# A change to a kernel

A Trainium2 kernel in raw Bass. Each change is traced through the code before it is run; then its result is given, and at the end why.

## The inputs

From the reference program:

~~~python
kernel_name = 'mk_audio_tower_d1_tok_aud1d1024_r4_793f22'
~~~

The reference program's inputs, by name, type and shape:

~~~text
x: float32 [16, 4000]
L0_tok_W_h: float32 [512, 32]
L0_tok_b_h: float32 [512]
L0_tok_W_o: float32 [256, 512]
L0_tok_b_o: float32 [256]
L0_tok_W_r: float32 [256, 32]
L0_tok_b_r: float32 [256]
L0_attn_W_dq: float32 [256, 64]
L0_attn_W_uq: float32 [64, 256]
L0_attn_W_dkv: float32 [256, 64]
L0_attn_W_uk: float32 [64, 256]
L0_attn_W_uv: float32 [64, 256]
L0_attn_W_o: float32 [256, 256]
L0_ffn_router_w: float32 [256, 8]
L0_ffn_router_b: float32 [8]
L0_ffn_w1: float32 [8, 256, 1024]
L0_ffn_b1: float32 [8, 1024]
L0_ffn_w2: float32 [8, 1024, 256]
L0_ffn_b2: float32 [8, 256]
~~~

## The kernel

This version passes the check below. Parts that the changes do not touch are left out, as marked.

~~~python
from contextlib import ExitStack
import concourse.bass as bass
from concourse import mybir
F32 = mybir.dt.float32
F32R = mybir.dt.float32r
BF16 = mybir.dt.bfloat16
I32 = mybir.dt.int32
U32 = mybir.dt.uint32
ALU = mybir.AluOpType
ACT = mybir.ActivationFunctionType
AX = mybir.AxisListType
B, L = 16, 4000
PATCH = 16
S = L // PATCH
TT = S // 2
NT = B * S // TT
NTOK = B * S
D = 256
DC = D // 128
I = 512
# ... lines 21 to 24 left out
E, F, TOPK = 8, 1024, 2
# ... lines 26 to 30 left out
KX = XT_TERMS + 3
ROWS = 256
# ... lines 33 to 37 left out
def build(nc, x, W_h, b_h, tW_o, b_o, W_r, b_r, W_dq, W_uq, W_dkv, W_uk, W_uv, aW_o,
          router_w, router_b, w1, b1, w2, b2, out):
    with ExitStack() as ctx:
# ... lines 41 to 46 left out
        ps = ctx.enter_context(nc.psum_tensor("ps", [128, 8, 512], F32))
# ... lines 48 to 52 left out
        count = sb("count", [128, E], F32)
# ... lines 54 to 58 left out
def tokenizer(env, ctx):
    nc, ps, ident, identb = env["nc"], env["ps"], env["ident"], env["identb"]
# ... lines 61 to 64 left out
    with ExitStack() as own:
# ... lines 66 to 101 left out
        with nc.Block() as block:
# ... lines 103 to 135 left out
            def _(dve):
                dve.memset(xst[:, :, XT_TERMS:KX], 1.0)
                dve.wait_ge(w_in, 80)
                dve.tensor_reduce(bsum[:, :], win[:, :, PATCH:2 * PATCH], AX.X, ALU.add)
                dve.drain()
                dve.tensor_tensor(bsum[:, :], bsum[:, :], bin_[:, :], ALU.add)
                dve.drain()
                dve.tensor_tensor(bsum[:, IC:NJ], bsum[:, IC:NJ], bout[:, :], ALU.add)
# ... lines 144 to 160 left out
            def _(pe):
                pe.wait_ge(ident_ready, 2)
                pe.wait_ge(won_in, 16)
                for k in range(2):
                    for q in range(4):
                        c, n = 2 * k + q // 2, q % 2
                        mm = pe.transpose(ps[:, 5 + k, q * 128:(q + 1) * 128],
                                          won[:, n, c * 128:(c + 1) * 128], ident[:, :])
                    mm.then_inc(won_ps, 1)
                pe.wait_ge(wst_ready, 1)
                for c in range(NJ):
                    mm = pe.transpose(ps[0:KX, 4, :].bitcast(BF16)[:, c * 128:(c + 1) * 128],
                                      wst[:, c, :], identb[:, :])
                mm.then_inc(wt_ps, 1)
                pe.wait_ge(xst_ready, 1)
                for t in range(NT):
                    mm = pe.transpose(ps[0:KX, t // 8, :].bitcast(BF16)[:, (t % 8) * 128:(t % 8) * 128 + TT],
                                      xst[:, t, :], identb[0:TT, 0:TT])
                    if t % 8 == 7:
                        mm.then_inc(xt_ps, 1)
# ... lines 181 to 185 left out
        with nc.Block() as block:
            @block.sync
            def _(sp):
# ... lines 189 to 195 left out
                def pair(e, first, last):
                    for u in range(2):
                        if not last:
# ... lines 199 to 242 left out
                pair(0, True)
                with dve.Fori(1, E) as e:
                    pair(e, False)
            @block.tensor
            def _(pe):
                def pair(e, first):
                    for u in range(2):
                        for c in range(IC):
                            mm = pe.matmul(ps[:, 2 * u + c // 2, (c % 2) * S:(c % 2 + 1) * S],
                                           wt[:, c * 128:(c + 1) * 128],
                                           xt[:, bass.ds((2 * e + u) * S, S)], start=True, stop=True)
                        mm.then_inc(hid_ps, 1)
                    for u in range(2):
                        if not first:
                            pe.wait_ge(h_ready, 2 * e + u - 1)
                        for t in range(2):
                            o = ps[0:TT, 4 + u, t * D:(t + 1) * D]
                            pe.matmul(o, xt[:, bass.ds((2 * e + u) * S + t * TT, TT)],
                                      wt[:, IC * 128:NJ * 128], start=True, stop=False)
                            if t == 0:
                                pe.wait_ge(hid_ready, 2 * e + u + 1)
                            for c in range(IC):
                                mm = pe.matmul(o, hid[u][:, c, t * TT:(t + 1) * TT], wot[:, c, :],
                                               start=False, stop=c == IC - 1)
                        mm.then_inc(h_ps, 1)
                        pe.nop().then_inc(hid_used, 1)
                pair(0, True)
                with pe.Fori(1, E) as e:
                    pair(e, False)
def attention(env):
    nc, ps, ident, identb, sem = env["nc"], env["ps"], env["ident"], env["identb"], env["sem"]
    W_dq, W_uq, W_dkv, W_uk, W_uv, aW_o = (env[k] for k in ("W_dq", "W_uq", "W_dkv", "W_uk", "W_uv", "aW_o"))
    router_w, router_b, acc, rows = (env[k] for k in ("router_w", "router_b", "acc", "rows"))
    count, region0 = env["count"], env["region0"]
    HALF = TT + 1
# ... lines 278 to 283 stand in the diff
            return own.enter_context(nc.sbuf_tensor(name, shape, dt))
        wd = sb("wd", [128, DC, 2, 2, LOW], F32)
        wuh = [sb(f"wuh{k}", [128, H // 2, 2, 4, DK], F32R) for k in range(2)]
        wul = [sb(f"wul{k}", [128, H // 2, 2, 4, DK], F32R) for k in range(2)]
        wvh, wvl = sb("wvh", [128, D], F32R), sb("wvl", [128, D], F32R)
        wo = sb("wo", [128, DC, D], F32)
        rw = sb("rw", [128, DC, E], F32)
        rb = sb("rb", [TT, 1, E], F32)
        ccol = sb("ccol", [128, 4], F32)
        s_q, s_k, s_c, k_one = (ccol[:, j:j + 1] for j in range(4))
        mask_q = sb("mask_q", [TT, 2, HALF], BF16)
        mask_k = sb("mask_k", [TT, 2, HALF], BF16)
        below = sb("below", [TT, TT], BF16)
        ones = sb("ones", [TT, 128], BF16)
        iota_i = sb("iota_i", [TT, E], I32)
        iota_e = sb("iota_e", [TT, 1, E], F32)
        tok_i = sb("tok_i", [TT, 2], I32)
        token = sb("token", [TT, 2], F32)
        reg_i = sb("reg_i", [128, E], I32)
        minus_half = sb("minus_half", [TT, 2], F32)
        h_ln = sb("h_ln", [TT, 2, D], F32)
        h_new = sb("h_new", [TT, 2, D], F32)
        st6 = sb("st6", [TT, 2, 2, 6], F32)
        mv = sb("mv", [TT, 2, 2, 2], F32)
        var_e = sb("var_e", [TT, 2, 2], F32)
        rstd = sb("rstd", [TT, 2, 2], F32)
        less_mean = sb("less_mean", [TT, 2, 2], F32)
        shift = sb("shift", [TT, 2, 2], F32)
        xn = sb("xn", [TT, 2, D], F32)
        xnt = sb("xnt", [128, DC, S], F32)
        cs = sb("cs", [128, 2, S], F32R)
        q_r, k_r = sb("q_r", [128, 2, S], F32R), sb("k_r", [128, 2, S], F32R)
        c_r = q_r
        qs = sb("qs", [128, NG, 2, S], F32R)
        ks = sb("ks", [128, NG, 2, S], F32R)
# ... lines 319 to 321 left out
        p_all = sb("p", [128, 2, 4, BS], F32)
# ... lines 323 to 328 left out
        on = xn
        ont = xnt
        x2t = sb("x2t", [128, DC, S], F32)
        pay = sb("pay", [TT, 2, PW], F32)
        lg = sb("lg", [TT, 2, E], F32)
# ... lines 334 to 341 left out
        rank = sb("rank", [TT, 2, E], F32)
# ... lines 343 to 347 left out
        with nc.Block() as block:
            @block.sync
            def _(sp):
# ... lines 351 to 359 left out
                sp.dma_start(rb[:, 0, :], router_b.rearrange("(o e) -> o e", o=1).broadcast_to([TT, E])).then_inc(rb_in, 16)
# ... lines 361 to 366 left out
            def _(pool):
# ... lines 368 to 388 left out
                pool.tensor_copy(count[:, :], reg_i[:, :])
# ... lines 390 to 423 left out
        s_ps, max_read, max_rows, max_ps, q_aug = (
            sem("s_ps"), sem("max_read"), sem("max_rows"), sem("max_ps"), sem("q_aug"))
        st_ps, exp_done, pv_ps, o_read = sem("st_ps"), sem("exp_done"), sem("pv_ps"), sem("o_read")
        v_ps, v_ready, c_ps, c_round, c_split = sem("v_ps"), sem("v_ready"), sem("c_ps"), sem("c_round"), sem("c_split")
        turn_o_ps, o_normed, turn_n_ps, on_turned, ao_ps, h_done = (
            sem("turn_o_ps"), sem("o_normed"), sem("turn_n_ps"), sem("on_turned"), sem("ao_ps"), sem("h_done"))
# ... lines 430 to 432 left out
        ln2_var, ln2_ready, x2_ready, x2_ps, x2_turned = (
            sem("ln2_var"), sem("ln2_ready"), sem("x2_ready"), sem("x2_ps"), sem("x2_turned"))
        lg_ps, lg_ready, lg_exp, hot_ready, rank_ps, slots_ready = (
            sem("lg_ps"), sem("lg_ready"), sem("lg_exp"), sem("hot_ready"), sem("rank_ps"), sem("slots_ready"))
        rank_read = sem("rank_read")
# ... lines 438 to 440 left out
        with nc.Block() as block:
            @block.sync
            def _(sp):
# ... lines 444 to 450 left out
                def keep(b):
                    sp.wait_ge(h_done, b + 1)
# ... lines 453 to 459 left out
                def ahead(b):
                    sp.wait_ge(xn_ready, b + 2)
                    load_ln(b + 2)
                ahead(1)
                keep(0)
                with sp.Fori(2, LAST) as b:
                    ahead(b)
                    load_res(b - 1, False)
                    keep(b - 1)
                for b in (LAST - 1, LAST):
                    load_res(b, False)
                    keep(b)
                sp.wait_ge(h_kept, 16 * B)
            @block.scalar
            def _(act):
                def exps(n, g, q):
                    act.wait_ge(st_ps, 2 * n + q + 1)
                    act.activation(p[:, g % 2, 2 * q:2 * q + 2, :], ps[0:TT, BST:BST + 2, 0:BS],
# ... lines 478 to 485 left out
                def round_c(b):
                    act.wait_ge(c_ps, b + 1)
                    act.activation(c_r[:, :, :].rearrange("p a n -> p (a n)"), ps[:, BM, 0:2 * S],
                                   ACT.Copy).then_inc(c_round, 1)
                def copy_v(b, first):
# ... lines 491 to 493 left out
                    act.copy(v[:, :, :, 0:DK], ps[0:TT, BM, :].rearrange("p (t h d) -> p t h d", t=2, d=DK)
                             ).then_inc(v_ready, 1)
# ... lines 496 to 498 left out
                def copy_turned(ready, b, dst, done):
                    act.wait_ge(ready, b + 1)
                    act.copy(dst[:, :, :].rearrange("p c n -> p (c n)"), ps[:, BM, 0:2 * S]).then_inc(done, 1)
                def exp_logits(b):
                    act.wait_ge(lg_ready, b + 1)
# ... lines 504 to 529 left out
                def body(b, before, last):
                    back1, back2 = before > 0, before > 1
                    for d in range(NG):
                        n = NG * b + d
                        if d == 2:
                            if back1:
                                act.wait_ge(turn_o_ps, 2 * b)
                            copy_o(n - 2, 0)
                        if back1 or d >= 2:
                            act.wait_ge(pv_ps, n - 1)
                        if d == 0 and back2:
                            ln2(b - 2, before == 2)
                        exps(n, d, 0)
                        if not (last and d > 0):
# ... lines 544 to 546 left out
                        if d == 3 and not last:
                            if back1:
                                ln1(b + 2, turn_n_ps, b)
                            else:
                                ln1(2)
                        if d == 0 and back2:
                            copy_turned(x2_ps, b - 2, x2t, x2_turned)
                        if d == 1 and back2:
                            exp_logits(b - 2)
                        if d == 2 and back1:
                            copy_turned(turn_n_ps, b - 1, ont, on_turned)
                        if d == 0 and back1 or d > 1:
                            copy_o(n - 1, (d - 1) % NG)
                        if d == 0:
                            copy_v(b, not back1)
                        if d == 0 and not last:
                            round_c(b + 1)
                        exps(n, d, 1)
                        if d == 3 and not last:
# ... lines 566 to 568 left out
                with act.Fori(3, LAST) as b:
                    body(b, 3, False)
                body(LAST, 3, True)
                ln2(LAST - 1)
                copy_turned(x2_ps, LAST - 1, x2t, x2_turned)
                copy_o(NG * B - 1, NG - 1)
                exp_logits(LAST - 1)
                copy_turned(turn_n_ps, LAST, ont, on_turned)
                ln2(LAST)
                copy_turned(x2_ps, LAST, x2t, x2_turned)
                exp_logits(LAST)
            @block.gpsimd
            def _(pool):
# ... lines 582 to 597 left out
                with pool.Fori(1, LAST - 1) as placed:
# ... lines 599 to 601 left out
                for b in (LAST - 1, LAST):
                    factors(b, 1, ln2_var, ln2_ready)
                    scatter(b)
                scatter(B)
                pool.wait_ge(scattered, 64 * B)
            @block.vector
            def _(dve):
                def split(out, r, factor, src, done):
                    dve.scalar_tensor_tensor(out=out, in0=r, scalar=factor, in1=src,
                                             op0=ALU.mult, op1=ALU.add).then_inc(done, 1)
# ... lines 612 to 618 left out
                def split_c(b):
                    dve.wait_ge(c_round, b + 1)
                    split(cs[:, :, :].rearrange("p a n -> p (a n)"), c_r[:, :, :].rearrange("p a n -> p (a n)"),
                          s_c, ps[:, BM, 0:2 * S], c_split)
                def maxima(m, q, first=False):
                    if q == 0 and not first:
                        dve.wait_ge(max_rows, m)
                    dve.wait_ge(s_ps, 2 * m + q + 1)
                    dve.tensor_reduce(mx[:, 0, 2 * q:2 * q + 2], ps[0:TT, BSC:BSC + 2, 0:HALF], AX.X, ALU.max)
                    dve.tensor_reduce(mx[:, 1, 2 * q:2 * q + 2], ps[0:TT, BSC:BSC + 2, HALF:BS], AX.X,
                                      ALU.max).then_inc(max_read, 1)
# ... lines 630 to 634 left out
                    dve.scalar_tensor_tensor(out=mxt[:, :, :, :, MAXROW + 1], in0=m4, scalar=-1.0,
                                             in1=mxt[:, :, :, :, MAXROW], op0=ALU.mult,
                                             op1=ALU.subtract).then_inc(max_rows, 1)
                def augment(n, g):
                    dve.wait_ge(max_ps, n + 1)
                    o = qs[:, g, :, :].rearrange("p a n -> p (a n)")
                    dve.tensor_tensor(o, ps[:, BQ, 0:2 * S], o, ALU.add).then_inc(q_aug, 1)
                def norm_o(b, t):
                    dve.wait_ge(turn_o_ps, 2 * b + t + 1)
                    o = ps[0:TT, BM, :].rearrange("p (h c) -> p h c", c=32)
                    dve.reciprocal(rden[:, t, :], o[:, :, DK])
                    dve.drain()
                    dve.tensor_tensor(on[:, t, :].rearrange("p (h c) -> p h c", c=DK), o[:, :, 0:DK],
                                      rden[:, t, :].unsqueeze(2).broadcast_to([TT, H, DK]),
                                      ALU.mult).then_inc(o_normed, 1)
                def stats(h, k, done):
                    for t in range(2):
                        dve.bn_stats(st6[:, k, t, :], h[:, t, :])
                    dve.drain()
                    for t in range(2):
                        dve.bn_aggr(mv[:, k, t, :], st6[:, k, t, :])
                    dve.drain()
                    dve.tensor_scalar(less_mean[:, k, :], mv[:, k, :, 0], -1.0, None, ALU.mult)
                    dve.tensor_scalar(var_e[:, k, :], mv[:, k, :, 1], EPS, None, ALU.add).then_inc(done, 1)
                def ln1_stats(b):
                    dve.wait_ge(ln_loaded, 16 * b + 16)
                    stats(h_ln, 0, ln1_var)
                def add_res(b, first):
                    dve.wait_ge(ao_ps, b + 1)
                    dve.wait_ge(res_loaded, 16 * b + 16)
                    if not first:
                        dve.wait_ge(h_kept, 16 * b)
                    dve.tensor_tensor(h_new[:, :, :].rearrange("p t d -> p (t d)"), ps[0:TT, BM, :],
                                      h_new[:, :, :].rearrange("p t d -> p (t d)"), ALU.add).then_inc(h_done, 1)
                    dve.drain()
# ... lines 670 to 676 stand in the diff
                        dve.max(top[:, t, :], lg[:, t, :])
                    dve.drain()
                    dve.tensor_tensor(lgx[:, :, :], lg[:, :, :], top[:, :, 0:1].broadcast_to([TT, 2, E]),
                                      ALU.subtract).then_inc(lg_ready, 1)
                def choose(b):
                    for t in range(2):
                        dve.max_index(topi[:, t, :], top[:, t, :], lg[:, t, :])
                    dve.drain()
                    dve.tensor_copy(topf[:, :, :], topi[:, :, 0:2])
                    dve.drain()
                    for k in range(2):
                        dve.tensor_tensor(hot[:, k, :, :], iota_e[:, :, :].broadcast_to([TT, 2, E]),
                                          topf[:, :, k:k + 1].broadcast_to([TT, 2, E]), ALU.is_equal)
                    dve.drain()
                    dve.tensor_tensor(hotb[:, :, :], hot[:, 0, :, :], hot[:, 1, :, :], ALU.add).then_inc(hot_ready, 1)
                def gates(b):
                    dve.wait_ge(lg_exp, b + 1)
                    dve.tensor_reduce(small[:, 0, :], ex[:, :, :], AX.X, ALU.add)
                    dve.drain()
                    dve.reciprocal(small[:, 1, :], small[:, 0, :])
                    dve.drain()
                    dve.tensor_tensor(ex[:, :, :], ex[:, :, :],
                                      small[:, 1, :].unsqueeze(2).broadcast_to([TT, 2, E]), ALU.mult)
                    dve.drain()
                    dve.tensor_tensor(pay[:, :, D:D + E], ex[:, :, :], hotb[:, :, :], ALU.mult)
# ... lines 702 to 714 stand in the diff
                    for k in range(2):
                        dve.tensor_reduce(slotf[:, :, k:k + 1], hot[:, k, :, :], AX.X, ALU.add)
                    dve.drain()
                    dve.tensor_copy(slot[:, :, :], slotf[:, :, :]).then_inc(slots_ready, 1)
                for b in range(2):
                    if b:
                        dve.wait_ge(xn_ready, b)
                    ln1_stats(b)
                    if b == 0:
                        split_c(0)
                for m in range(3):
                    split_qk(m, m)
                    if m < 2:
                        for q in range(2):
                            maxima(m, q, m == 0)
                        rows_of_max(m)
                    if m == 0:
                        augment(0, 0)
                def body(b, before, last):
                    back1, back2 = before > 0, before > 1
                    for d in range(NG):
                        n = NG * b + d
                        more = not (last and d > 1)
                        if d == 2 and back1:
# ... lines 739 to 756 stand in the diff
                            augment(n + 1, (d + 1) % NG)
                        if more:
# ... lines 759 to 768 stand in the diff
                    body(b, b, False)
# ... lines 770 to 785 stand in the diff
                def project(m, g):
                    for k, bank, done in ((0, BQ, q_ps), (1, BK, k_ps)):
                        for r in range(2):
                            o = ps[:, bank, r * S:(r + 1) * S]
                            w = 2 * g + r
                            pe.matmul(o, wuh[k][:, w, :, :, :].rearrange("p a r d -> p (a r d)"), cs[:, k, :],
                                      start=True, stop=False)
                            mm = pe.matmul(o, wul[k][:, w, :, :, :].rearrange("p a r d -> p (a r d)"), cs[:, k, :],
                                           start=False, stop=True)
                        mm.then_inc(done, 1)
                def masked(bank, mask, parts):
                    both = ps[0:TT, bank, 0:2 * S].rearrange("p (k n) -> p k n", k=2)[:, :, 0:HALF]
                    pe.matmul(both, identb[0:TT, 0:TT], mask[:, :, :], start=True, stop=False,
                              skip_group_check=True)
                    for lhs, rhs, o in parts:
                        mm = pe.matmul(o, lhs, rhs, start=False, stop=True, skip_group_check=True)
                    return mm
                def scores(m, g, q):
                    for a in range(2):
                        rr = slice(a * LOW, (a + 1) * LOW)
                        mm = masked(BSC + a, mask_q, [
                            (qs[rr, g, q, 0:TT], ks[rr, g, q, 0:HALF], ps[0:TT, BSC + a, 0:HALF]),
                            (qs[rr, g, q, TT:S], ks[rr, g, q, :], ps[0:TT, BSC + a, HALF:BS])])
                    mm.then_inc(s_ps, 1)
                def scores_t(n, g, q):
                    for a in range(2):
                        rr = slice(a * LOW, (a + 1) * LOW)
                        mm = masked(BST + a, mask_k, [
                            (ks[rr, g, q, 0:TT], qs[rr, g, q, :], ps[0:TT, BST + a, 0:S]),
                            (ks[rr, g, q, TT:S], qs[rr, g, q, S - HALF:S], ps[0:TT, BST + a, S:BS])])
                    mm.then_inc(st_ps, 1)
                def values(n, g):
                    for j in range(4):
                        h = 4 * g + j
                        o = ps[32 * j:32 * j + DK + 1, BO_, 0:S]
                        pe.matmul(o, v[:, 0, h, :], p[:, g % 2, j, 0:S], start=True, stop=False,
                                  skip_group_check=True)
                        mm = pe.matmul(o[:, S - HALF:S], v[:, 1, h, :], p[:, g % 2, j, S:BS], start=False, stop=True,
                                       skip_group_check=True)
                    mm.then_inc(pv_ps, 1)
                def turn_max(n, g):
                    for r in range(2):
                        for t in range(2):
                            mm = pe.transpose(ps[:, BQ, r * S + t * TT:r * S + (t + 1) * TT],
                                              mxt[:, t, r, :, :].rearrange("p a c -> p (a c)"), ident[0:TT, 0:TT])
                    mm.then_inc(max_ps, 1)
                def values_of(b):
                    for t in range(2):
                        o = ps[0:TT, BM, t * D:(t + 1) * D]
                        c = cs[:, 1, t * TT:(t + 1) * TT]
                        pe.matmul(o, c, wvh[:, :], start=True, stop=False)
                        mm = pe.matmul(o, c, wvl[:, :], start=False, stop=True)
                    mm.then_inc(v_ps, 1)
                def compress(b):
                    for k in range(2):
                        for c in range(DC):
                            mm = pe.matmul(ps[:, BM, k * S:(k + 1) * S],
                                           wd[:, c, k, :, :].rearrange("p r l -> p (r l)"), xnt[:, c, :],
                                           start=c == 0, stop=c == DC - 1)
                    mm.then_inc(c_ps, 1)
                def turn(src, done):
                    for c in range(DC):
                        for t in range(2):
                            mm = pe.transpose(ps[:, BM, c * S + t * TT:c * S + (t + 1) * TT],
                                              src[:, t, c * 128:(c + 1) * 128], ident[0:TT, 0:TT])
                    mm.then_inc(done, 1)
                def turn_o(t):
                    for g in range(NG):
                        mm = pe.transpose(ps[0:TT, BM, g * 128:(g + 1) * 128],
                                          os_[:, g, t * TT:(t + 1) * TT], ident[:, :])
                    mm.then_inc(turn_o_ps, 1)
                def out_proj():
                    for t in range(2):
                        for c in range(DC):
                            mm = pe.matmul(ps[0:TT, BM, t * D:(t + 1) * D], ont[:, c, t * TT:(t + 1) * TT],
                                           wo[:, c, :], start=c == 0, stop=c == DC - 1)
                    mm.then_inc(ao_ps, 1)
# ... lines 863 to 873 stand in the diff
                    pe.matmul(o[2], ones[:, :], hotb[:, 0, :], start=True, stop=False)
                    pe.matmul(o[2], ones[:, :], hotb[:, 1, :], start=False, stop=True).then_inc(rank_ps, 1)
                pe.wait_ge(xn_ready, 1)
                turn(xn, xt_ps)
                pe.wait_ge(xn_turned, 1)
                compress(0)
                pe.wait_ge(xn_ready, 2)
                pe.wait_ge(c_split, 1)
                turn(xn, xt_ps)
                for m in range(3):
                    if m:
                        pe.wait_ge(q_split, m)
                        pe.wait_ge(k_split, m)
                    project(m, m)
                    if m < 2:
                        pe.wait_ge(q_split, m + 1)
                        pe.wait_ge(k_split, m + 1)
                        for q in range(2):
                            if m or q:
                                pe.wait_ge(max_read, 2 * m + q)
                            scores(m, m, q)
                    if m == 0:
                        pe.wait_ge(max_rows, 1)
                        turn_max(0, 0)
                        pe.wait_ge(max_ps, 1)
                        pe.wait_ge(q_aug, 1)
                def body(b, before, last):
                    back1, back2 = before > 0, before > 1
                    for d in range(NG):
                        n = NG * b + d
                        proj, ahead, turned = not (last and d > 0), not (last and d > 1), not (last and d == 3)
# ... lines 905 to 917 stand in the diff
                        scores_t(n, d, 0)
                        if proj:
                            pe.wait_ge(c_split, b + 1 if d == 0 else b + 2)
                            pe.wait_ge(k_split, n + 3)
                            project(n + 3, (d + 3) % NG)
                        if d == 0:
                            pe.wait_ge(xn_turned, b + 2)
                        if d == 0 and back2:
                            pe.wait_ge(x2_ready, b - 1)
# ... lines 927 to 943 stand in the diff
                            turn(on, turn_n_ps)
                        if d == 0:
                            if back2:
                                pe.wait_ge(x2_turned, b - 1)
                            values_of(b)
                        if back1 or d > 0:
                            if d == 1:
                                pe.wait_ge(v_ready, b + 1)
                            if back1 or d > 1:
                                pe.wait_ge(o_read, n - 1)
                            values(n - 1, (d - 1) % NG)
                        if turned:
                            pe.wait_ge(max_rows, n + 2)
                            if proj:
                                pe.wait_ge(q_split, n + 4)
                            turn_max(n + 1, (d + 1) % NG)
                        if d == 0 and not last:
                            pe.wait_ge(v_ready, b + 1)
                            compress(b + 1)
                        if d == 2 and back1:
                            pe.wait_ge(on_turned, b)
                            out_proj()
                        pe.wait_ge(exp_done, 2 * n + 1)
                        scores_t(n, d, 1)
                        if d == 1 and back1:
# ... lines 969 to 977 stand in the diff
                            pe.wait_ge(xn_ready, b + 3)
                            turn(xn, xt_ps)
                for b in range(3):
                    body(b, b, False)
                with pe.Fori(3, LAST) as b:
# ... lines 983 to 1013 stand in the diff
    nc, ps, ident, sem = env["nc"], env["ps"], env["ident"], env["sem"]
    acc, rows, out, b2 = (env[k] for k in ("acc", "rows", "out", "b2"))
    w1s, w2s, b1s, count, region0 = (env[k] for k in ("w1s", "w2s", "b1s", "count", "region0"))
    SPARE = E * REGION
    STEPS = NTOK // ROWS + 1
    with ExitStack() as own:
        def sb(name, shape, dt):
            return own.enter_context(nc.sbuf_tensor(name, shape, dt))
        step_i = sb("step_i", [1, STEPS], I32)
        step = sb("step", [1, 1, STEPS], F32)
        tile_i = sb("tile_i", [1, W16], I32)
        tile = sb("tile", [1, W16, 1], F32)
        exp_i = sb("exp_i", [1, E], I32)
        expert = sb("expert", [1, 1, E], F32)
        over = sb("over", [1, E, STEPS], F32)
        used = sb("used", [1, E], F32)
        need = sb("need", [1, E], F32)
        ends = [sb(f"ends{k}", [1, E], F32) for k in range(2)]
        begin = sb("begin", [1, E], F32)
        base = sb("base", [1, E], F32)
        mine = sb("mine", [1, W16, E], F32)
        work = sb("work", [1, W16, E], F32)
        row_f = sb("row_f", [1, W16], F32)
        any_f = sb("any_f", [1, W16], F32)
        exp_f = sb("exp_f", [1, W16], F32)
        table = sb("table", [1, 2, W16], I32)
        part_i = sb("part_i", [128, RP], I32)
        part = sb("part", [128, RP], F32)
        padding = sb("padding", [128, RP, PW], F32)
        starts = sb("starts", [1, E], I32)
        b2_all = sb("b2_all", [128, E, D], F32)
        target = sb("target", [128, RP], I32)
        zero = sb("zero", [128, RP], I32)
        base_ready, pads_ready, padded, spare_out, b2_in = (
            sem("base_ready"), sem("pads_ready"), sem("padded"), sem("spare_out"), sem("b2_in"))
        with nc.Block() as block:
            @block.sync
            def _(sp):
                sp.dma_start(b2_all[:, :, :], b2.rearrange("(o e) d -> o e d", o=1).broadcast_to([128, E, D])
# ... lines 1053 to 1074 left out
            def _(dve):
# ... lines 1076 to 1084 left out
                dve.tensor_scalar(padding[:, :, D + E], part[:, :], float(NTOK), None, ALU.add)
                dve.tensor_copy(starts[:, :], count[0:1, :])
                dve.drain()
                dve.nop().then_inc(pads_ready, 1)
                tt(used[:, :], count[0:1, :], region0[0:1, :], ALU.subtract)
                tt(over[:, :, :], used[:, :].unsqueeze(2).broadcast_to([1, E, STEPS]),
                   step[:, :, :].broadcast_to([1, E, STEPS]), ALU.is_gt)
                dve.tensor_reduce(need[:, :], over[:, :, :], AX.X, ALU.add)
                dve.drain()
                src = need
                for k, shift in enumerate((1, 2, 4)):
                    dst = ends[k % 2]
                    dve.tensor_copy(dst[:, 0:shift], src[:, 0:shift])
                    tt(dst[:, shift:E], src[:, shift:E], src[:, 0:E - shift], ALU.add)
                    src = dst
                last = src
                tt(begin[:, :], last[:, :], need[:, :], ALU.subtract)
                dve.scalar_tensor_tensor(out=base[:, :], in0=begin[:, :], scalar=-float(ROWS), in1=region0[0:1, :],
                                         op0=ALU.mult, op1=ALU.add)
                dve.drain()
                wide = [1, W16, E]
                tt(mine[:, :, :], tile[:, :, :].broadcast_to(wide), begin[:, :].unsqueeze(1).broadcast_to(wide), ALU.is_ge)
                tt(work[:, :, :], tile[:, :, :].broadcast_to(wide), last[:, :].unsqueeze(1).broadcast_to(wide), ALU.is_lt)
                tt(mine[:, :, :], mine[:, :, :], work[:, :, :], ALU.mult)
                tt(work[:, :, :], mine[:, :, :], expert[:, :, :].broadcast_to(wide), ALU.mult)
                dve.tensor_reduce(exp_f[:, :], work[:, :, :], AX.X, ALU.add)
                dve.tensor_reduce(any_f[:, :], mine[:, :, :], AX.X, ALU.add)
                dve.drain()
                tt(work[:, :, :], mine[:, :, :], base[:, :].unsqueeze(1).broadcast_to(wide), ALU.mult)
                dve.tensor_reduce(row_f[:, :], work[:, :, :], AX.X, ALU.add)
# ... lines 1115 to 1118 left out
                tt(row_f[:, :], row_f[:, :], tile[:, :, 0], ALU.add)
                dve.scalar_tensor_tensor(out=row_f[:, :], in0=any_f[:, :], scalar=-float(SPARE), in1=row_f[:, :],
                                         op0=ALU.mult, op1=ALU.add)
                dve.drain()
                dve.tensor_scalar(row_f[:, :], row_f[:, :], float(SPARE), None, ALU.add)
# ... lines 1124 to 1140 left out
        BT, BH, BY = 0, 1, 5
# ... lines 1142 to 1148 left out
        with nc.Block() as block:
# ... lines 1150 to 1172 left out
            def _(act):
# ... lines 1174 to 1188 left out
                def step(i, u, first=False, ahead=2):
                    if ahead:
# ... lines 1191 to 1193 left out
                    if ahead > 1:
# ... lines 1195 to 1200 left out
                for i in range(2 * LOOPED, NTILE):
                    step(i, i % 2, ahead=min(2, NTILE - 1 - i))
            @block.vector
            def _(dve):
# ... lines 1205 to 1221 left out
                def result(i, u, first):
# ... lines 1223 to 1227 left out
                    dve.tensor_tensor(yt[u][:, :, :], ps[:, BY + u, :].rearrange("p (t d) -> p t d", d=D),
                                      b2_all[:, bass.ds(e, 1), :].broadcast_to([128, RP, D]), ALU.add)
# ... lines 1230 to 1238 left out
                def step(i, u, first=False, ahead=2):
                    if ahead:
# ... lines 1241 to 1243 left out
                    if ahead > 1:
                        low_x(i + 2, u)
                    result(i, u, first)
                    if ahead > 1:
# ... lines 1248 to 1254 left out
                for i in range(2 * LOOPED, NTILE):
                    step(i, i % 2, ahead=min(2, NTILE - 1 - i))
            @block.gpsimd
            def _(pool):
                def add(i, u, first):
# ... lines 1260 to 1262 left out
                    pool.tensor_tensor(target[:, :], toki[u][:, :], zero[:, :], ALU.add)
                    pool.drain()
                    for t in range(RP):
                        pool.indirect_dma_start(
                            out=acc[:, :], out_offset=bass.IndirectOffsetOnAxis(ap=target[:, t:t + 1], axis=0),
                            in_=yt[u][:, t, :], in_offset=None, compute_op=ALU.add).then_inc(y_added, 16)
                add(0, 0, True)
                add(1, 1, False)
                with pool.Fori(1, NTILE // 2) as k:
                    for u in range(2):
                        add(2 * k + u, u, False)
                if NTILE % 2:
                    add(NTILE - 1, 0, False)
            @block.tensor
            def _(pe):
                def expert_of(i):
                    return pe.value_load(table[0:1, 1, bass.ds(i, 1)], min_val=0, max_val=E - 1)
                def turn(i, u):
                    pe.wait_ge(rows_in[u], 8 * i + 16 - 8 * u)
                    for c in range(DC):
                        for t in range(RP):
                            mm = pe.transpose(ps[:, BT, c * ROWS + t * 128:c * ROWS + (t + 1) * 128],
                                              pay[u][:, t, c * 128:(c + 1) * 128], ident[:, :])
                    mm.then_inc(xt_ps, 1)
                def up(i, u, e, first=False):
                    pe.wait_ge(x_split, i + 1)
                    for j in range(FC):
# ... lines 1290 to 1292 left out
                        for c in range(DC):
                            for wp, xp in ((0, 0), (0, 1), (1, 0)):
                                w = w1s[:, bass.ds(e, 1), c, wp, j * 128:(j + 1) * 128].rearrange("p o f -> p (o f)")
                                mm = pe.matmul(hidden(j), w, xs[u][:, c, xp, :], start=n == 0, stop=n == 3 * DC - 1)
                                n += 1
                        if j % HC == HC - 1:
                            mm.then_inc(h_ps, 1)
                def down(i, u, e, first):
                    if not first:
                        pe.wait_ge(y_ready, i - 1)
                    for t in range(RP):
                        for j in range(FC):
                            if t == 0 and j % HC == 0:
                                pe.wait_ge(h_split, 2 * i + j // HC + 1)
                            for hp, wp in ((0, 0), (0, 1), (1, 0)):
                                w = w2s[:, bass.ds(e, 1), j, wp, :].rearrange("p o d -> p (o d)")
                                mm = pe.matmul(ps[:, BY + u, t * D:(t + 1) * D], hs[u][:, j, hp, t * 128:(t + 1) * 128],
                                               w, start=j == 0 and hp == 0 and wp == 0, stop=j == FC - 1 and hp == 1)
                    mm.then_inc(y_ps, 1)
                def step(i, u, e, e_next, first=False, ahead=2):
                    if ahead:
                        up(i + 1, 1 - u, e_next)
                    if ahead > 1:
                        turn(i + 2, u)
                    down(i, u, e, first)
                turn(0, 0)
                e0, e1, e2 = (expert_of(i) for i in range(3))
                up(0, 0, e0, True)
                turn(1, 1)
# ... lines 1322 to 1329 left out
                for n, i in enumerate(left):
                    step(i, i % 2, of[n], of[n + 1], ahead=min(2, NTILE - 1 - i))
# ... lines 1332 to 1334 left out
def kernel(**inputs):
# ... lines 1336 to 1344 left out
    args.append(nc.dram_tensor("out_0", (B, S, D), F32, kind="ExternalOutput").ap())
# ... lines 1346 to 1348 left out
~~~

## The check

Each version is built for the chip and then run in the instruction-level simulator with its race detector on. The run must end, and the outputs must be finite and agree with the reference within bounds. A version can fail by a data race, a semaphore race, a deadlock, NaN or inf, wrong values, a read of memory that it has not written, or a refusal by the build. The simulator fills memory that was never written with NaN and refuses most reads of bytes that still belong to an earlier tile.

## Change 1, to the kernel above

~~~diff
--- before.py
+++ after.py
@@ -278,6 +278,7 @@
     BS = HALF + S
     MAXROW = 3 * DK
     BQ, BK, BSC, BST, BO_, BM = 0, 1, 2, 4, 6, 7
+    BR = BS + 2 * E
     LAST = B - 1
     with ExitStack() as own:
         def sb(name, shape, dt):
@@ -670,7 +671,7 @@
                     stats(h_new, 1, ln2_var)
                 def logits(b):
                     dve.wait_ge(lg_ps, b + 1)
-                    dve.tensor_tensor(lg[:, :, :], ps[0:TT, BM, 0:2 * E].rearrange("p (t e) -> p t e", e=E),
+                    dve.tensor_tensor(lg[:, :, :], ps[0:TT, BSC, BS:BS + 2 * E].rearrange("p (t e) -> p t e", e=E),
                                       rb[:, :, :].broadcast_to([TT, 2, E]), ALU.add)
                     dve.drain()
                     for t in range(2):
@@ -702,13 +703,15 @@
                     dve.tensor_copy(pay[:, :, D + E], token[:, :])
                     dve.drain()
                     dve.tensor_scalar(token[:, :], token[:, :], float(S), None, ALU.add)
+                def take_ranks(b):
+                    dve.wait_ge(rank_ps, b + 1)
+                    dve.tensor_tensor(rank[:, :, :],
+                                      ps[0:TT, BSC, BR:BR + 2 * E].rearrange("p (t e) -> p t e", e=E),
+                                      count[0:TT, :].unsqueeze(1).broadcast_to([TT, 2, E]), ALU.add)
+                    dve.drain()
+                    dve.tensor_tensor(count[:, :], count[:, :], ps[:, BSC, BR + 2 * E:BR + 3 * E],
+                                      ALU.add).then_inc(rank_read, 1)
                 def place(b):
-                    dve.wait_ge(rank_ps, b + 1)
-                    r = ps[0:TT, BM, 0:3 * E].rearrange("p (t e) -> p t e", e=E)
-                    dve.tensor_tensor(rank[:, :, :], r[:, 0:2, :],
-                                      count[0:TT, :].unsqueeze(1).broadcast_to([TT, 2, E]), ALU.add)
-                    dve.drain()
-                    dve.tensor_tensor(count[:, :], count[:, :], ps[:, BM, 2 * E:3 * E], ALU.add).then_inc(rank_read, 1)
                     for k in range(2):
                         dve.tensor_tensor(hot[:, k, :, :], hot[:, k, :, :], rank[:, :, :], ALU.mult)
                     dve.drain()
@@ -739,18 +742,20 @@
                             norm_o(b - 1, 1)
                         if d == 3 and back1:
                             add_res(b - 1, not back2)
+                        if d == 1 and back2:
+                            logits(b - 2)
                         if more:
                             maxima(n + 2, 0)
-                        if d == 1 and back2:
-                            logits(b - 2)
                         if not (last and d > 0):
                             if back1 or d > 0:
                                 dve.wait_ge(st_ps, 2 * n)
                             split_qk(n + 3, (d + 3) % NG)
-                        if d == 3 and back2:
-                            place(b - 2)
                         if d == 1 and back1:
                             norm_o(b - 1, 0)
+                        if d == 1 and back2:
+                            choose(b - 2)
+                        if d == 2 and back2:
+                            take_ranks(b - 2)
                         if more:
                             maxima(n + 2, 1)
                         if not (last and d == 3):
@@ -759,10 +764,9 @@
                             rows_of_max(n + 2)
                         if d == 0 and not last:
                             split_c(b + 1)
-                        if d == 1 and back2:
-                            choose(b - 2)
                         if d == 2 and back2:
                             gates(b - 2)
+                            place(b - 2)
                         if d == 1 and not last:
                             ln1_stats(b + 2)
                 for b in range(3):
@@ -770,16 +774,18 @@
                 with dve.Fori(3, LAST) as b:
                     body(b, 3, False)
                 body(LAST, 3, True)
+                norm_o(LAST, 0)
                 logits(LAST - 1)
-                norm_o(LAST, 0)
                 norm_o(LAST, 1)
                 choose(LAST - 1)
                 gates(LAST - 1)
+                take_ranks(LAST - 1)
                 place(LAST - 1)
                 add_res(LAST, False)
                 logits(LAST)
                 choose(LAST)
                 gates(LAST)
+                take_ranks(LAST)
                 place(LAST)
             @block.tensor
             def _(pe):
@@ -863,11 +869,11 @@
                 def route_logits():
                     for t in range(2):
                         for c in range(DC):
-                            mm = pe.matmul(ps[0:TT, BM, t * E:(t + 1) * E], x2t[:, c, t * TT:(t + 1) * TT],
+                            mm = pe.matmul(ps[0:TT, BSC, BS + t * E:BS + (t + 1) * E], x2t[:, c, t * TT:(t + 1) * TT],
                                            rw[:, c, :], start=c == 0, stop=c == DC - 1)
                     mm.then_inc(lg_ps, 1)
                 def ranks():
-                    o = [ps[0:TT if k < 2 else 128, BM, k * E:(k + 1) * E] for k in range(3)]
+                    o = [ps[0:TT if k < 2 else 128, BSC, BR + k * E:BR + (k + 1) * E] for k in range(3)]
                     pe.matmul(o[0], below[:, :], hotb[:, 0, :], start=True, stop=True)
                     pe.matmul(o[1], below[:, :], hotb[:, 1, :], start=True, stop=False)
                     pe.matmul(o[1], ones[:, 0:TT], hotb[:, 0, :], start=False, stop=True)
@@ -905,13 +911,10 @@
                         if ahead:
                             pe.wait_ge(k_split, n + 3)
                             pe.wait_ge(max_read, 2 * n + 4)
+                            if d == 1 and back2:
+                                pe.wait_ge(x2_turned, b - 1)
+                                route_logits()
                             scores(n + 2, (d + 2) % NG, 0)
-                        if d == 1 and back2:
-                            if last:
-                                pe.wait_ge(v_ready, B)
-                            else:
-                                pe.wait_ge(c_split, b + 2)
-                            route_logits()
                         pe.wait_ge(q_aug, n + 1)
                         if back1 or d > 0:
                             pe.wait_ge(exp_done, 2 * n)
@@ -927,17 +930,17 @@
                             turn(pay, x2_ps)
                         if d == 1 and back1:
                             pe.wait_ge(o_read, NG * b)
-                            if back2:
-                                pe.wait_ge(lg_ready, b - 1)
+                            if last:
+                                pe.wait_ge(v_ready, B)
                             else:
                                 pe.wait_ge(c_split, b + 2)
                             turn_o(0)
-                        if d == 3 and back2:
-                            pe.wait_ge(h_done, b)
+                        if ahead:
+                            pe.wait_ge(max_read, 2 * n + 5)
+                        if d == 2 and back2:
                             pe.wait_ge(hot_ready, b - 1)
                             ranks()
                         if ahead:
-                            pe.wait_ge(max_read, 2 * n + 5)
                             scores(n + 2, (d + 2) % NG, 1)
                         if d == 2 and back1:
                             pe.wait_ge(o_normed, 2 * b)
@@ -969,9 +972,7 @@
                             pe.wait_ge(o_normed, 2 * b - 1)
                             turn_o(1)
                         if d == 3 and not last:
-                            if back2:
-                                pe.wait_ge(rank_read, b - 1)
-                            elif back1:
+                            if back1:
                                 pe.wait_ge(h_done, b)
                             else:
                                 pe.wait_ge(c_split, b + 2)
@@ -983,31 +984,30 @@
                     body(b, 3, False)
                 body(LAST, 3, True)
                 pe.wait_ge(x2_ready, LAST)
-                pe.wait_ge(rank_read, LAST - 1)
+                pe.wait_ge(h_done, LAST)
                 turn(pay, x2_ps)
                 pe.wait_ge(exp_done, 2 * NG * B)
                 pe.wait_ge(o_read, NG * B - 1)
                 values(NG * B - 1, NG - 1)
                 pe.wait_ge(o_read, NG * B)
                 pe.wait_ge(x2_turned, LAST)
+                turn_o(0)
+                pe.wait_ge(rank_read, LAST - 1)
                 route_logits()
-                pe.wait_ge(lg_ready, LAST)
-                turn_o(0)
                 pe.wait_ge(o_normed, 2 * B - 1)
                 turn_o(1)
                 pe.wait_ge(o_normed, 2 * B)
+                turn(on, turn_n_ps)
                 pe.wait_ge(hot_ready, LAST)
                 ranks()
-                pe.wait_ge(rank_read, LAST)
-                turn(on, turn_n_ps)
                 pe.wait_ge(on_turned, B)
                 out_proj()
                 pe.wait_ge(x2_ready, B)
                 pe.wait_ge(h_done, B)
                 turn(pay, x2_ps)
                 pe.wait_ge(x2_turned, B)
+                pe.wait_ge(rank_read, LAST)
                 route_logits()
-                pe.wait_ge(lg_ready, B)
                 pe.wait_ge(hot_ready, B)
                 ranks()
 def experts(env):
~~~

### Trace

1. The hunks, in order.
 - `BR = BS + 2 * E`: new column offset.
 - `logits`: reads `ps[0:TT, BSC, BS:BS+2E]` instead of bank BM.
 - `take_ranks` is cut out of `place`; it reads bank BSC, columns from BR, writes `rank` and `count`, and increments `rank_read`.
 - Vector body: `logits` before `maxima(n+2, 0)`; `choose` and `take_ranks` before `maxima(n+2, 1)`; `place` goes from d=3 to d=2.
 - Vector tail is reordered.
 - `route_logits` and `ranks` write bank BSC.
 - Tensor body: `route_logits` goes before `scores(.., 0)`, `ranks` before `scores(.., 1)` at d=2; waits on `c_split`, `lg_ready`, `h_done` and `rank_read` are altered or dropped.
 - Tensor tail is reordered, with new `rank_read` and `h_done` waits.

2. Columns. S = 4000/16 = 250, TT = 125, HALF = 126, BS = 376, E = 8, so BR = 392. Logits use 376:392, ranks 392:408, totals 408:416. All lie below 512, and scores write only 0:376 of banks 2 and 3. No bytes are shared. The operands are fp32 PSUM reads on VectorE with one PSUM input each, which is legal.

3. Do the accumulate bits hurt? The Trainium skill's PSUM page states that a first matmul clears bits over the whole bank but not data. `route_logits` follows `pe.wait_ge(max_read, 2 * n + 4)`, so earlier scores have been read, and each of its groups is finished before the next start. `masked` starts afterwards; logits data stay. `ranks` follows `max_read >= 2n+5` when `ahead` holds. The values survive.

4. Last block, d=2: `ahead` is false, so no `max_read` wait precedes `ranks`. n = 62. Could `maxima(63, 1)` still be reading bank 2? `choose` now increments `hot_ready` before that maxima, so `hot_ready` does not cover it. However, `pe.wait_ge(q_aug, n + 1)` = 63 comes earlier on this queue, and `augment(62)` is issued on the Vector queue at d=1 after `maxima(63, 1)`. VectorE is strict FIFO, so this closes.

5. Deadlock, b = 3, d = 1 (n = 13). PE waits `max_read >= 30`, and `x2_turned >= 2` was already waited for at d=0 before `values_of`. `route_logits` raises `lg_ps` to 2; `logits(1)` waits for 2, then `maxima(15, 0)` waits for `s_ps`. `norm_o(2, 0)` needs `turn_o(0)`, which PE reaches after `c_split >= 5`, given by `split_c(4)` at d=0. `choose(1)` gives `hot_ready` 2. At d=2 (n = 14) PE waits `max_read >= 33`, given by `maxima(16, 0)`, then `hot_ready >= 2`, then issues `ranks`; `take_ranks(1)` waits `rank_ps >= 2`, then `maxima(16, 1)` follows. No cycle.

6. BM reuse. At d=1 `turn_o(0)` waits `c_split >= b+2` (or `v_ready >= B` in the last block), so the compress or values read is over. At d=3 `turn(xn)` waits `h_done >= b`, given by `add_res(b-1)`. With logits and ranks gone from BM, the dropped waits on `lg_ready` and `rank_read` guarded nothing there.

7. Tail. `turn(pay, x2_ps)` waits `h_done >= 15`. `turn_o(0)` follows `x2_turned >= 15`. `route_logits` waits `rank_read >= 14`; `take_ranks(13)` at LAST, d=2 is the fourteenth. On the Vector queue `norm_o(15, 0)`, `logits(14)` and `norm_o(15, 1)` match the PE order. `ranks` waits `hot_ready >= 15`, which follows the logits read. The last `route_logits` waits `rank_read >= 15`. No scores matmul remains, so bank 2 has one user at a time.

8. `rank`, `count`, `hot`. `rank` is drained inside `take_ranks` before `place` multiplies by it. The next `choose` overwrites `hotb` after `rank_ps` was waited for. `place` at d=2 still follows `logits`, which depends on `x2_ready`; the scatter lines that free `slot` are left out.

9. Now the bank itself in the steady body. PE issues, with nothing between,
 `route_logits()`
 `scores(n + 2, (d + 2) % NG, 0)`
 The first raises `lg_ps` on its last matmul. Vector waits `dve.wait_ge(lg_ps, b + 1)` and reads `ps[0:TT, BSC, BS:BS + 2 * E]`. Meanwhile `scores` with a = 0 writes `ps[0:TT, BSC, ..]` by the mask matmul and two more. Is there a wait that holds PE until that read ends? The waits before `scores` are `k_split`, `max_read >= 2n+4` and `x2_turned`, all earlier than `route_logits`; none concerns `lg_ready`. The only waiter on `lg_ready` in the printed lines is ScalarE. So a TensorE write and a VectorE read meet in bank 2, partitions 0 to 124, all four quadrants, unordered.

10. Disjoint columns do not save it: the PSUM page says two engines on one bank and quadrant raise a collision even at disjoint columns, and asks for guarding by bank × quadrant. The first meeting is at b = 2, d = 1 (n = 9), the first trip with `back2`.

11. The same shape recurs at d=2: `ranks()` is followed at once by `scores(n + 2, .., 1)`, while `take_ranks` reads `ps[.., BSC, BR..]` after `rank_ps`. `max_read >= 2n+5` was waited for before `ranks` and does not cover it. At d=2 in the last block no scores follow, so that trip is clean.

12. The old code had no such pair in these lines: after logits in BM the next BM writer `turn_o(0)` waited for `lg_ready`, and after ranks `turn(xn)` waited for `rank_read`.

13. Weighing. Counts, deadlock, bytes and accumulate bits close. What stays open is the bank conflict of step 9, met first, then step 11. It is unordered on every schedule, and the overlap is likely because the score matmuls stream right behind the semaphore increment. The doubt is whether the detector works by bank or by bytes; by bytes alone nothing overlaps and the version would pass. Forecast: a race on PSUM bank 2 between `scores` and `logits`.

Verdict before the run: it fails with a data race (chance of passing: 30 in 100).

### Result

The version failed with a data race.

~~~text
PsumBankConflict: PSUM bank conflict (core 0): DVE READ(ps) and the earlier PE WRITE(ps) both use PSUM bank 2, partitions 0-31, and nothing orders them: the earlier instruction is PE instruction #779 and engine DVE is only synchronized with PE instructions through #778.
Prior Instruction I-2631 :  PE Matmult out=[dt.float32@ps_set+1024:[[4096, 125], [250, 2], [1, 126]]] in=[dt.bfloat16@mask_q_set:[[252, 125], [1, 252]], dt.bfloat16@identb_set:[[128, 125], [1, 125]]] start_tensor_calc=True stop_tensor_calc=False tile_size=(128, 128) tile_position=(0, 0) 
Current Instruction I-1464 : DVE TensorTensor wait:S[lg_ps]>=1 out=[dt.float32@lg_set:[[16, 125], [1, 16]]] in=[dt.float32@ps_set+1400:[[4096, 125], [1, 16]], dt.float32@rb_set:[[8, 125], [0, 2], [1, 8]]] op=AluOpType.add 
~~~

## Trying a fix

Step 9 found it: PE #779 is the mask matmul at `ps_set+1024`, bank 2; `logits` reads 1400 = 1024 + 376, and `lg_ps` covers only #778. Scores must wait for `lg_ready`. Step 11's pair needs `rank_read` likewise.

~~~diff
--- before.py
+++ after.py
@@ -915,4 +915,5 @@
                                 pe.wait_ge(x2_turned, b - 1)
                                 route_logits()
+                                pe.wait_ge(lg_ready, b - 1)
                             scores(n + 2, (d + 2) % NG, 0)
                         pe.wait_ge(q_aug, n + 1)
@@ -941,4 +942,5 @@
                             pe.wait_ge(hot_ready, b - 1)
                             ranks()
+                            pe.wait_ge(rank_read, b - 1)
                         if ahead:
                             scores(n + 2, (d + 2) % NG, 1)
~~~

`logits(b - 2)` brings `lg_ready` to b - 1 and `take_ranks(b - 2)` brings `rank_read` to b - 1, each after its last read of bank 2. On VectorE both precede the `maxima` call that needs the held scores, so no cycle shows. The last block's wait is met too. The remaining risk is a second fault in left-out lines, such as the reuse of `slot` after the earlier `place`; it seems small. Chance of passing: 86 in 100.

The patched version passed the check.

The run confirms that the two waits together leave no race that the check reports; the patched version was not run on a chip. It cures the fault, though neither hunk was tested alone. Given up is the overlap of `logits` and `take_ranks` with the next scores. `lg_ready` comes after the bank read, past the two `dve.max` calls and the subtraction in `logits`, and the last block's `rank_read` wait at d=2 has no scores behind it.

## Why change 1 failed

The rule that decides is the Trainium skill's PSUM page: two engines are kept apart by bank and quadrant, not by address. A chip is exposed too: where the two accesses overlap in time, the page reports `PSUM_COLLISION`, mostly with wrong data read, even at disjoint columns. Before the change, bank `BM` was protected by the waits on `lg_ready` and `rank_read`.

The trace in hindsight. The forecast of the trace was right. Step 9 decided it, and step 10 supplied the rule and the first trip, n = 9.

Recounted: `BR` = 392, `max_read` 30 and 33, `c_split` 5, `q_aug` 63, all agree.

Step 8 left the freeing of `slot` to left-out lines; the patched version passed with `place` still at d=2. Step 13's doubt whether detection goes by bank or by bytes is settled: by bank and partitions.

Step 11's second fault, `take_ranks` against `scores(n + 2, .., 1)`, was not run to a report. The patched version orders that pair by the wait on `rank_read` after `ranks()`.

To carry over. When small matmul results move into spare columns of a bank that another stream keeps writing, check that the read by another engine is ordered against the next tensor write to that bank in the same 32-partition quadrants as well as against its own producer; disjoint columns do not excuse it.
